# A change to a kernel

A Trainium2 kernel in raw Bass. Each change is traced through the code before it is run; then its result is given, and at the end why.

## The inputs

From the reference program:

~~~python
kernel_name = 'mk_xattn_seq_d1_seqx_r2_5eebc4'
~~~

The reference program's inputs, by name, type and shape:

~~~text
x: float32 [2, 2048, 512]
ctx_768: float32 [2, 77, 384]
mask_BxS2_if1: int32 [2, 77]
L0_xattn_Wq: float32 [512, 4096]
L0_xattn_Wk: float32 [384, 4096]
L0_xattn_Wv: float32 [384, 4096]
L0_xattn_Wo: float32 [4096, 512]
L0_xattn_gamma: float32 [512]
L0_xattn_beta: float32 [512]
~~~

## The kernel

This version passes the check below. Parts that the changes do not touch are left out, as marked.

~~~python
from contextlib import ExitStack
import concourse.bass as bass
from concourse import mybir
F32 = mybir.dt.float32
F32R = mybir.dt.float32r
I32 = mybir.dt.int32
ALU = mybir.AluOpType
ACT = mybir.ActivationFunctionType
AX_X = mybir.AxisListType.X
P = 128
BANK = 512
EPS = 1e-5
DMA_INC = 16
HALF_LOWEST = -3.0e38
PAD_FROM = 96
class Shapes:
    def __init__(self, x_tiles, ctx_t, w_proj, w_out, mask):
        self.tiles = x_tiles.shape[0]
        self.model_t = x_tiles.shape[2]
        self.model = self.model_t * P
        self.ctx_t = ctx_t.shape[1]
        self.toks = ctx_t.shape[2]
# ... lines 23 to 27 left out
        self.half = self.row // 2
# ... lines 29 to 33 left out
    def key_rows(self, j):
        return min(P, self.row - j * P)
def transposes_during(s):
    plan, j = [], 0
    for h in range(s.heads + 1):
        ready = []
        while j < s.key_t and j * P + s.key_rows(j) <= s.keys * h:
            ready += [(j, b) for b in range(s.batches)]
            j += 1
        plan.append(ready)
    return plan
def build(nc, x_tiles, x_rows, ctx_t, wk, wq_t, wv, wo, mask, gamma, beta, out):
    s = Shapes(x_tiles, ctx_t, wk, wo, mask)
    T, H, USES = s.tiles, s.heads, 2 * s.heads
    W_RING, XT_RING, X_RING, OUT_RING = 3, 2, 3, 3
    CHUNK = 2
    CHUNKS = T // CHUNK
    WARM_UP = 8
    FREE_VW = 3
    FULL_PROJ, FULL_OUT = 3, 2
    SPLIT_VALUES = (H, *range(H + 4, USES - 1))
    FULL_VALUES = (H + 2, H + 3, H + 4)
    NPAIRS = T // 2
    A11, A12, A22, S1, S2, S3, S4 = range(7)
    T1, T2, T4, T3 = range(4)
    PRODUCTS, SPLITS, COMBINED = 7, 4, 5
    KT = s.model_t // 2
    T_ORDER = (T1, T2, T3, T4)
    T_STEPS = {T1: 3, T2: 5, T3: 6, T4: 8}
    T_PARTS = [(n, b) for n in T_ORDER for b in range(s.batches)]
# ... lines 64 to 68 left out
    with ExitStack() as stack:
        def sb(name, shape, dt=F32):
            return stack.enter_context(nc.sbuf_tensor(name, shape, dt))
        def sem(name):
            return stack.enter_context(nc.semaphore(name))
# ... lines 74 to 77 left out
        beta_sb = sb("beta_sb", [P, s.model])
        mask_sb = sb("mask_sb", [P, s.toks], I32)
        mask_low = sb("mask_low", [P, s.toks])
        s1 = sb("s1", [P, s.half])
        minus_half = sb("minus_half", [P, 1])
        ones = nc.const_aps.tensor(1.0, [P, s.model], mybir.dt.bfloat16)
        with ExitStack() as late:
            def lt(name, shape, dt=F32):
                return late.enter_context(nc.sbuf_tensor(name, shape, dt))
            xo_lo0 = lt("xo_lo0", [P, 7, KT, P], F32R)
            x_sum = lt("x_sum", [P, 4, KT, P])
            xo_hi0 = lt("xo_hi0", [P, 7, KT, P], F32R)
            xo_lo1 = lt("xo_lo1", [P, 7, KT, P], F32R)
            lt("gap0", [P, 256])
            xo_hi1 = lt("xo_hi1", [P, 7, KT, P], F32R)
            lt("gap1", [P, 256])
            mask_bias = lt("mask_bias", [P, s.batches, s.half])
            lt("gap3", [P, P])
            x_in = [lt(f"x_in{n}", [P, CHUNK, s.model]) for n in range(X_RING)]
            xo_hi, xo_lo = [xo_hi0, xo_hi1], [xo_lo0, xo_lo1]
        with ExitStack() as raw:
            w_proj_sb = [raw.enter_context(nc.sbuf_tensor(f"w_proj{n}", [P, s.dim_t, s.ctx_t, P], F32))
                         for n in range(W_RING)]
            w_out_sb = [raw.enter_context(nc.sbuf_tensor(f"w_out{n}", [P, s.model_t, s.dim_t, P], F32))
                        for n in range(W_RING)]
        w_proj_lo = [sb(f"w_proj_lo{n}", [P, s.dim_t, s.ctx_t, P], F32R) for n in range(W_RING)]
        w_out_lo = [sb(f"w_out_lo{n}", [P, s.model_t, s.dim_t, P], F32R) for n in range(W_RING)]
        with ExitStack() as values:
            v_t0 = values.enter_context(nc.sbuf_tensor("v_t0", [P, s.dim_t, s.toks], F32))
            values.enter_context(nc.sbuf_tensor("gap6", [P, s.dim_t, s.toks], F32))
            v_t = [v_t0, values.enter_context(nc.sbuf_tensor("v_t1", [P, s.dim_t, s.toks], F32))]
        kv_t = [sb(f"kv_t{n}", [P, s.dim_t, 2 * s.toks], F32R) for n in range(2)]
        with ExitStack() as spare:
            t_tmp3 = spare.enter_context(nc.sbuf_tensor("t_tmp3", [P, KT, s.half], F32))
        rest = [sb(f"rest{n}", [P, 2, s.toks]) for n in range(2)]
        with ExitStack() as spare:
            t_tmp4 = [spare.enter_context(nc.sbuf_tensor(f"t_tmp4_{n}", [P, KT, s.half], F32)) for n in range(3)]
        w_out_hi1 = sb("w_out_hi1", [P, s.model_t, s.dim_t, P], F32R)
        a_hi = sb("a_hi", [P, s.model_t, s.batches, s.row], F32R)
        a_lo = sb("a_lo", [P, s.model_t, s.batches, s.row], F32R)
        w_proj_hi = []
        def vw_and_proj(name, n):
            with ExitStack() as early:
                early.enter_context(nc.sbuf_tensor(f"vw_first{n}", [P, FREE_VW, s.batches, s.model], F32R))
                w_proj_hi.append(early.enter_context(nc.sbuf_tensor(f"w_proj_hi{n}", [P, s.dim_t, s.ctx_t, P], F32R)))
            return sb(name, [P, s.key_t, s.batches, s.model], F32R)
        vw_hi = vw_and_proj("vw_hi", 0)
        vw_lo = vw_and_proj("vw_lo", 1)
        with ExitStack() as spare:
            t_tmp5 = [spare.enter_context(nc.sbuf_tensor(f"t_tmp5_{n}", [P, KT, s.half], F32)) for n in range(3)]
        xt_in = [sb(f"xt_in{n}", [P, CHUNK, s.model]) for n in range(XT_RING)]
        t_hi0 = sb("t_hi0", [P, 3, KT, s.half], F32R)
        t_lo0 = sb("t_lo0", [P, 3, KT, s.half], F32R)
        t_hi1 = sb("t_hi1", [P, 3, KT, s.half], F32R)
        t_hi, t_lo = [t_hi0, t_hi1], [t_lo0, t_lo1]
        c12 = sb("c12", [P, s.half])
        sb("gap2", [P, 288])
        prob1 = sb("prob1", [P, s.row])
        neg_max = [sb(f"neg_max{n}", [P, H]) for n in range(2)]
        sums = [sb(f"sums{n}", [P, H]) for n in range(2)]
        inv_sums = sb("inv_sums", [P, H])
        stats = sb("stats", [P, 1, 6])
        mean_var = [sb(f"mean_var{n}", [P, 2]) for n in range(2)]
        var_eps0 = sb("var_eps0", [P, 1])
        rstd0 = sb("rstd0", [P, 1])
        with nc.sbuf_tensor("w_out_hi0", [P, s.model_t, s.dim_t, P], F32R) as w_out_hi0, \
                nc.sbuf_tensor("vw_t", [P, s.model_t, s.batches, s.row], F32) as vw_t, \
                nc.sbuf_tensor("ctx_split", [P, s.ctx_t, 2 * s.toks], F32R) as ctx_split:
            w_out_hi = [w_out_hi0, w_out_hi1]
        c2 = sb("c2", [P, s.row])
        u2_w2 = sb("u2_w2", [P, 2, s.half])
        u2, w2 = u2_w2[:, 0, :], u2_w2[:, 1, :]
        prob = [sb("prob0", [P, s.row]), prob1]
        assert s.dim_t * s.toks == s.row
        kv_full = [prob1[:, :].rearrange("p (m k) -> p m k", m=s.dim_t),
                   t_tmp4[0][:, :, :].rearrange("p a n -> p (a n)").rearrange("p (m k) -> p m k", m=s.dim_t)]
        pt_hi = [sb(f"pt_hi{n}", [P, s.key_t, P], F32R) for n in range(2)]
        pt_lo = [sb(f"pt_lo{n}", [P, s.key_t, P], F32R) for n in range(2)]
        sb("gap5", [P, s.model])
        centred = [sb(f"centred{n}", [P, s.model]) for n in range(2)]
        out_sb = [sb(f"out_sb{n}", [P, s.model]) for n in range(OUT_RING)]
        var_eps = [var_eps0, sb("var_eps1", [P, 1])]
        rstd = [rstd0, sb("rstd1", [P, 1])]
        stats_last = sb("stats_last", [P, 2, 6])
        pairs = [stack.enter_context(nc.psum_tensor(f"pair{n}", [P, 2, 512], F32)) for n in range(4)]
        ps_scores = pairs[1::-1]
        bank_a, bank_b = ps_scores[0][:, 0, :], ps_scores[0][:, 1, :]
        bank_d, bank_e = ps_scores[1][:, 0, :], ps_scores[1][:, 1, :]
        ps_pt = pairs[2]
        pt_blocks = ps_pt[:, :, :].rearrange("p a n -> p (a n)")[:, 0:s.key_t * P]\
            .rearrange("p (j q) -> p j q", q=P)
        ps_out = pairs[3]
        ps_proj = pairs[0:2]
        ps_outp = pairs[2:4]
        def ps_vw(h, b):
            return (ps_proj[1] if h < H - 1 else ps_proj[0] if h < H else ps_outp[1])[:, b, :]
        ld_ctx, ld_mask, ld_gamma, ld_beta = sem("ld_ctx"), sem("ld_mask"), sem("ld_gamma"), sem("ld_beta")
        ld_first = [sem(f"ld_first{n}") for n in range(s.dim_t)]
        ld_second = [sem(f"ld_second{n}") for n in range(s.dim_t)]
        ld_third = [sem(f"ld_third{n}") for n in range(2)]
        ld_w_proj = [sem(f"ld_w_proj{n}") for n in range(W_RING)]
        ld_w_out = [sem(f"ld_w_out{n}") for n in range(W_RING)]
        ld_xt = [sem(f"ld_xt{n}") for n in range(XT_RING)]
        ld_x = [sem(f"ld_x{n}") for n in range(X_RING)]
        stored = [sem(f"stored{n}") for n in range(OUT_RING)]
        stored_last = sem("stored_last")
        pe_proj, pe_outp, pe_vw = sem("pe_proj"), sem("pe_outp"), sem("pe_vw")
        pe_pt, pe_out = sem("pe_pt"), sem("pe_out")
        pe_last, pe_prod = sem("pe_last"), sem("pe_prod")
        act_ctx_hi, act_p_hi, act_o_hi = sem("act_ctx_hi"), sem("act_p_hi"), sem("act_o_hi")
        act_kv_hi, act_a_hi, act_vw_t, act_vw_hi = sem("act_kv_hi"), sem("act_a_hi"), sem("act_vw_t"), sem("act_vw_hi")
        act_exp, act_pt_hi = sem("act_exp"), sem("act_pt_hi")
        act_scaled, act_t_hi, act_xo_hi, act_s1 = sem("act_scaled"), sem("act_t_hi"), sem("act_xo_hi"), sem("act_s1")
        act_x = sem("act_x")
        act_exp_a, act_seed, pe_open = sem("act_exp_a"), sem("act_seed"), sem("pe_open")
        dve_mask, dve_ctx_lo, dve_o_lo = sem("dve_mask"), sem("dve_ctx_lo"), sem("dve_o_lo")
        dve_kv_lo, dve_rest = sem("dve_kv_lo"), sem("dve_rest")
        dve_a_lo, dve_vw_lo = sem("dve_a_lo"), sem("dve_vw_lo")
        dve_max, dve_inv, dve_prob = sem("dve_max"), sem("dve_inv"), sem("dve_prob")
        dve_pt_lo, dve_resid, dve_stats, dve_mv = sem("dve_pt_lo"), sem("dve_resid"), sem("dve_stats"), sem("dve_mv")
        dve_ve, dve_rows, dve_t, dve_t_lo = sem("dve_ve"), sem("dve_rows"), sem("dve_t"), sem("dve_t_lo")
        dve_comb, dve_half_max = sem("dve_comb"), sem("dve_half_max")
        dve_vw_sum, dve_kv_sum = sem("dve_vw_sum"), sem("dve_kv_sum")
        dve_centred, dve_pad, dve_last = sem("dve_centred"), sem("dve_pad"), sem("dve_last")
        pool_const, pool_p_lo = sem("pool_const"), sem("pool_p_lo")
        pool_rstd, pool_out = sem("pool_rstd"), sem("pool_out")
        pool_sum, pool_xo_lo = sem("pool_sum"), sem("pool_xo_lo")
        LAST = T - 1
        COLS = s.model // 2
        last_ab = ps_scores[0][:, :, 0:COLS]
        def halves_of(t):
            return t.rearrange("p (a n) -> p a n", a=2)
        def use(n, ring):
            return DMA_INC * (n // ring + 1)
        def first(pair):
            return pair[:, :, 0:s.toks]
        def second(pair):
            return pair[:, :, s.toks:2 * s.toks]
        def by_batch(ap):
            return ap.rearrange("p m (b k) -> p m b k", b=s.batches)
        def head_cols(t, half, h):
            return t[:, 2 * half:2 * half + 2, :, h * s.keys:(h + 1) * s.keys]
        def tile_cols(w, m):
            return w[:, m, :, :]
        def half_cols(w, half):
            return w[:, 2 * half:2 * half + 2, :, :]
        def block_of(chunk, tile, half):
            cols = slice(half * KT * P, (half + 1) * KT * P)
            return xt_in[chunk % XT_RING][:, tile, cols].rearrange("p (k q) -> p k q", q=P)
        def right(a, b, half, cols):
            return a[:, half * KT:(half + 1) * KT, b, cols * s.half:(cols + 1) * s.half]
        def t_at(t, a, n, b):
            return right(a, b, 0, 1) if n == T3 else t[b][:, n, :, :]
        def whole(u):
            return u < FULL_PROJ or u in FULL_VALUES
        def whole_out(u):
            return u < FULL_OUT or (u >= H and u not in SPLIT_VALUES)
        def summed_kv(u):
            return whole_out(u) and not whole(u)
        def rounded_before(u):
            return sum(not whole(v) for v in range(u))
        def split_before(u):
            return sum(not whole_out(v) for v in range(u))
        def summed_before(u):
            return 2 * sum(not whole_out(v) for v in range(H, u))
        def value_of(u):
            return kv_full[u] if u < FULL_OUT else v_t[u % 2][:, :, :]
        def nth_product(p, n):
            return PRODUCTS * p + n
        def s3_done(p):
            return nth_product(p, 5 if p < 2 else 4)
        def c11_done(p):
            return nth_product(p, 4 if p < 2 else 5)
        def use_w_out(u):
            return use(u - (W_RING if u % W_RING == 0 else 0), W_RING)
        def use_w_proj(u):
            return use(u - (W_RING if u % W_RING < 2 else 0), W_RING)
        t_tmp = [[t_tmp5[0][:, :, :], prob1[:, :].rearrange("p (k n) -> p k n", k=KT), t_tmp4[0][:, :, :],
                  t_tmp4[2][:, :, :]],
                 [t_tmp5[1][:, :, :], t_tmp3[:, :, :], t_tmp4[1][:, :, :], t_tmp5[2][:, :, :]]]
        T_IN = {T1: 0, T2: 1, T4: 0, T3: 2}
        def right_steps(b):
            x, y, z, w = t_tmp[b]
            hi = [[right(a_hi, b, half, cols).bitcast(F32) for cols in range(2)] for half in range(2)]
            lo = [[right(a_lo, b, half, cols).bitcast(F32) for cols in range(2)] for half in range(2)]
            return [(z, hi[0][1], lo[0][1], ALU.add), (w, z, hi[0][0], ALU.subtract), (x, w, lo[0][0], ALU.subtract),
                    (w, hi[1][1], lo[1][1], ALU.add), (y, w, x, ALU.subtract),
                    (z, w, z, ALU.subtract),
                    (w, hi[1][0], y, ALU.subtract), (x, w, lo[1][0], ALU.add)]
        t_steps = [right_steps(b) for b in range(s.batches)]
        def steps_of(n):
            at = T_ORDER.index(n)
            return range(T_STEPS[T_ORDER[at - 1]] if at else 0, T_STEPS[n])
        def t_done(n, b):
            ahead = [part for part in T_PARTS if t_no[part] <= t_no[n, b]]
            return sum(len(steps_of(m)) for m, _ in ahead)
        def batch_of(p):
            return 2 * p // s.per_batch
# ... lines 276 to 278 left out
        def _(sp):
            xt_v = x_tiles.rearrange("t p k q -> p t (k q)")
            x_v = x_rows.rearrange("(t p) n -> p t n", p=P)
            def load_xt(c):
                if c < XT_RING:
                    sp.wait_ge(act_t_hi, len(T_PARTS))
                    sp.wait_ge(dve_t_lo, len(T_PARTS))
                else:
                    sp.wait_ge(act_xo_hi, SPLITS * (c - XT_RING + 1))
                    sp.wait_ge(pool_sum, 4 * (c - XT_RING + 1))
                    sp.wait_ge(pool_xo_lo, SPLITS * (c - XT_RING + 1))
                sp.dma_start(xt_in[c % XT_RING][:, :, :], xt_v[:, CHUNK * c:CHUNK * (c + 1), :])\
                  .then_inc(ld_xt[c % XT_RING], DMA_INC)
            def load_x(c):
                if c >= X_RING:
                    sp.wait_ge(dve_resid, CHUNK * (c - X_RING + 1))
                sp.dma_start(x_in[c % X_RING][:, :, :], x_v[:, CHUNK * c:CHUNK * (c + 1), :])\
                  .then_inc(ld_x[c % X_RING], DMA_INC)
# ... lines 297 to 308 left out
            def load_w_out(u):
                src = (wq_t, wo)[u // H][u % H]
                if u >= W_RING:
                    sp.wait_ge(pe_outp, 2 * (u - W_RING + 1))
                if u == 0:
                    for half in range(2):
                        sp.dma_start(half_cols(w_out_sb[0], half), half_cols(src, half)).then_inc(ld_third[half], DMA_INC)
                else:
                    sp.dma_start(w_out_sb[u % W_RING][:, :, :, :], src).then_inc(ld_w_out[u % W_RING], DMA_INC)
# ... lines 318 to 333 left out
            for i in range(T + OUT_RING):
# ... lines 335 to 338 left out
                t = i - OUT_RING
                if t == LAST:
                    sp.wait_ge(dve_last, 2)
                    sp.dma_start(out[t * P:(t + 1) * P, 0:COLS], out_sb[t % OUT_RING][:, 0:COLS])\
                      .then_inc(stored[t % OUT_RING], DMA_INC)
                elif t >= 0:
                    sp.wait_ge(pool_out, t + 1)
                    if t == LAST - 1:
                        sp.wait_ge(dve_last, 1)
                    sp.dma_start(out[t * P:(t + 1) * P, :], out_sb[t % OUT_RING][:, :])\
# ... lines 349 to 353 left out
        def _(pe):
            def short_product(pair, bank, w_hi, w_lo, moving, m, tiles):
                steps = [(w, n, k) for k in range(tiles) for w, n in ((w_hi, 2 * s.toks), (w_lo, s.toks))]
                steps[-2:] = steps[:-3:-1]
                for at, (w, n, k) in enumerate(steps):
                    mm = pe.matmul(pair[:, bank, 0:n], w[:, m, k, :], moving[:, k, 0:n],
                                   start=(at == 0), stop=(at == len(steps) - 1))
                return mm
            def full_product(pair, bank, w, moving, m, tiles):
                for k in range(tiles):
                    mm = pe.matmul(pair[:, bank, 0:s.toks], w[:, m, k, :], moving[:, k, 0:s.toks],
                                   start=(k == 0), stop=(k == tiles - 1))
                return mm
            def wait_kv(u, half):
                if summed_kv(u):
                    pe.wait_ge(dve_kv_sum, 2 * sum(summed_kv(v) for v in range(u)) + half + 1)
                elif whole_out(u):
                    pe.wait_ge(act_kv_hi, 2 * u + half + 1)
                else:
                    pe.wait_ge(dve_kv_lo, 2 * split_before(u) + half + 1)
# ... lines 374 to 400 left out
            def wait_out(u, half):
                if u < H:
                    pe.wait_ge(dve_a_lo, 2 * u + half + 1)
                elif whole_out(u):
                    pe.wait_ge(act_vw_t, 2 * (u - H) + half + 1)
                else:
                    pe.wait_ge(dve_vw_sum, summed_before(u) + half + 1)
# ... lines 408 to 453 left out
            def product(p, bank, left, right_hi, right_lo, begin=True):
                hi, lo = xo_hi[p % 2], xo_lo[p % 2]
                passes = [(hi, right_hi), (hi, right_lo), (lo, right_hi)]
                for k in range(KT):
                    for n, (xs, r) in enumerate(passes):
                        mm = pe.matmul(bank[:, 0:s.half], xs[:, left, k, :], r[:, k, :],
                                       start=(begin and k == 0 and n == 0),
                                       stop=(k == KT - 1 and n == len(passes) - 1),
                                       skip_group_check=not begin)
                mm.then_inc(pe_prod, 1)
            def open_bank_a():
                wait_kv(USES - 1, 1)
                pe.wait_ge(dve_vw_lo, sum(len(part) for part in plan[:H - 1]))
                pe.matmul(bank_a[:, 0:s.half], ones[:, 0:P], ones[:, 0:s.half], start=True, stop=True)\
                  .then_inc(pe_open, 1)
            def first_products(p):
                b = batch_of(p)
                if p == 0:
                    pe.wait_ge(act_t_hi, len(T_PARTS))
                    pe.wait_ge(dve_t_lo, len(T_PARTS))
                pe.wait_ge(act_seed, p + 1)
                pe.wait_ge(act_xo_hi, SPLITS * p + 1)
# ... lines 476 to 486 left out
            def product_on_a(p):
                b = batch_of(p)
                pe.wait_ge(act_s1, p + 1)
                product(p, bank_a, A12, right(a_hi, b, 1, 0), right(a_lo, b, 1, 0), False)
            def product_s3(p):
                b = batch_of(p)
                pe.wait_ge(act_xo_hi, SPLITS * p + 4)
                pe.wait_ge(pool_xo_lo, SPLITS * p + 3)
                pe.wait_ge(dve_comb, COMBINED * p + 1)
                product(p, bank_b, S3, t_at(t_hi, a_hi, T3, b), t_at(t_lo, a_lo, T3, b))
            def last_products(p):
                b = batch_of(p)
                pe.wait_ge(dve_comb, COMBINED * p + 2)
                product(p, bank_d, S4, right(a_hi, b, 1, 1), right(a_lo, b, 1, 1))
                pe.wait_ge(pool_xo_lo, SPLITS * p + 4)
                pe.wait_ge(dve_comb, COMBINED * p + 3)
                product(p, bank_b, A22, t_at(t_hi, a_hi, T4, b), t_at(t_lo, a_lo, T4, b), False)
            def transpose_prob(i):
                pe.wait_ge(dve_prob, i + 1)
                if i >= 1:
                    pe.wait_ge(dve_pt_lo, i)
                for j in range(s.key_t):
                    rows = s.key_rows(j)
                    mm = pe.transpose(ps_pt[0:rows, j // 4, (j % 4) * P:(j % 4 + 1) * P],
                                      prob[i % 2][:, j * P:j * P + rows], identity[:, :])
                mm.then_inc(pe_pt, 1)
# ... lines 513 to 525 left out
            def last_out_rows():
                b = LAST // s.per_batch
                pe.wait_ge(dve_pt_lo, LAST + 1)
                pe.wait_ge(act_x, 1)
                hi, lo = pt_hi[LAST % 2], pt_lo[LAST % 2]
                passes = [(hi, vw_hi), (hi, vw_lo), (lo, vw_hi)]
                for half in range(2):
                    cols = slice(half * COLS, (half + 1) * COLS)
                    for j in range(s.key_t):
                        for n, (ps, v) in enumerate(passes):
                            mm = pe.matmul(last_ab[:, half, :], ps[:, j, :], v[:, j, b, cols], start=False,
                                           stop=(j == s.key_t - 1 and n == len(passes) - 1), skip_group_check=True)
                    mm.then_inc(pe_last, 1)
# ... lines 539 to 583 left out
        def _(act):
# ... lines 585 to 588 left out
            def round_ctx():
                act.wait_ge(ld_ctx, DMA_INC)
                act.activation(ctx_split[:, :, 0:s.toks], ctx_sb[:, :, :], ACT.Copy).then_inc(act_ctx_hi, 1)
            def round_w_proj(u):
                act.wait_ge(ld_w_proj[u % W_RING], use_w_proj(u))
                if u >= FULL_PROJ + 2:
                    act.wait_ge(pe_proj, 2 * (u - 1))
                for half in range(2):
                    act.activation(half_cols(w_proj_hi[u % 2], half), half_cols(w_proj_sb[u % W_RING], half),
                                   ACT.Copy).then_inc(act_p_hi, 1)
            def round_w_out(u):
                act.wait_ge(ld_w_out[u % W_RING], use_w_out(u))
                if u > FULL_OUT:
                    act.wait_ge(pe_outp, 2 * (u - 1))
                for half in range(2):
                    act.activation(half_cols(w_out_hi[u % 2], half), half_cols(w_out_sb[u % W_RING], half),
                                   ACT.Copy).then_inc(act_o_hi, 1)
            def round_kv(u):
                if u >= 2:
                    act.wait_ge(pe_outp, 2 * (u - 1))
                to = value_of(u) if whole_out(u) else kv_t[u % 2]
                for half in range(2):
                    act.wait_ge(pe_proj, 2 * u + half + 1)
                    act.activation(to[:, 2 * half:2 * half + 2, 0:s.toks], first(ps_proj[half]),
                                   ACT.Copy, scale=kv_scale[u]).then_inc(act_kv_hi, 1)
            def take_out_product(u, half):
                act.wait_ge(pe_outp, 2 * u + half + 1)
                to, done = (a_hi, act_a_hi) if u < H else (vw_t, act_vw_t)
                act.activation(head_cols(to, half, u % H), by_batch(first(ps_outp[half])), ACT.Copy).then_inc(done, 1)
            def split_vw(h):
                for j, b in plan[h]:
                    rows = s.key_rows(j)
                    act.wait_ge(pe_vw, group_no[j, b] + 1)
                    if rows < P:
                        act.wait_ge(dve_pad, 2)
                    act.activation(vw_hi[0:rows, j, b, :], ps_vw(h, b)[0:rows, 0:s.model], ACT.Copy)\
                       .then_inc(act_vw_hi, 1)
            def seed(p):
                if p == 0:
                    act.wait_ge(pe_open, 1)
                    act.wait_ge(dve_rows, s.batches)
                else:
                    act.wait_ge(act_exp_a, p)
                act.activation(bank_a[:, 0:s.half], mask_bias[:, batch_of(p), :], ACT.Copy).then_inc(act_seed, 1)
            def exps_first(p):
                i = 2 * p
                act.wait_ge(dve_half_max, p + 1)
                for h in range(H):
                    if h == H // 2:
# ... lines 638 to 640 left out
                        act.wait_ge(dve_max, i + 1)
                    at = h % (H // 2) * s.keys
                    src = (bank_a if h < H // 2 else c12)[:, at:at + s.keys]
                    e = act.activation(prob[i % 2][:, h * s.keys:(h + 1) * s.keys], src, ACT.Exp,
                                       bias=neg_max[i % 2][:, h:h + 1], accum_out=sums[i % 2][:, h:h + 1])
                e.then_inc(act_exp, 1)
            def exps_second(p):
                i = 2 * p + 1
                act.wait_ge(dve_max, i + 1)
                for h in range(H):
                    cols = slice(h * s.keys, (h + 1) * s.keys)
                    e = act.activation(prob[i % 2][:, cols], c2[:, cols], ACT.Exp,
                                       bias=neg_max[i % 2][:, h:h + 1], accum_out=sums[i % 2][:, h:h + 1])
                e.then_inc(act_exp, 1)
            def round_t(n, b):
                act.wait_ge(dve_t, t_done(n, b))
                act.activation(t_at(t_hi, a_hi, n, b), t_tmp[b][T_IN[n]], ACT.Copy).then_inc(act_t_hi, 1)
            def round_blocks(p):
# ... lines 659 to 670 left out
            def round_sums(p):
                act.wait_ge(pool_sum, 4 * p + 2)
                act.activation(xo_hi[p % 2][:, S1:S2 + 1, :, :], x_sum[:, 0:2, :, :], ACT.Copy).then_inc(act_xo_hi, 1)
                act.wait_ge(pool_sum, 4 * p + 4)
                act.activation(xo_hi[p % 2][:, S3:S4 + 1, :, :], x_sum[:, 2:4, :, :], ACT.Copy).then_inc(act_xo_hi, 1)
            def copy_s1(p):
                act.wait_ge(pe_prod, PRODUCTS * p + 1)
                if p > 0:
                    act.wait_ge(dve_comb, COMBINED * (p - 1) + 1)
                act.activation(s1[:, :], bank_a[:, 0:s.half], ACT.Copy).then_inc(act_s1, 1)
            def split_pt(i):
                act.wait_ge(pe_pt, i + 1)
                if i >= 2:
                    act.wait_ge(pe_out, i - 1)
                act.activation(pt_hi[i % 2][:, :, :], pt_blocks, ACT.Copy).then_inc(act_pt_hi, 1)
            def scale(i):
                c = centred[i % 2][:, :]
                act.wait_ge(pool_rstd, i + 1)
                act.wait_ge(dve_centred, i + 1)
                act.activation(c, c, ACT.Copy, scale=rstd[i % 2][:, 0:1]).then_inc(act_scaled, 1)
            def scale_first_half(i):
                c = centred[i % 2][:, 0:COLS]
                act.wait_ge(pool_rstd, i + 1)
                act.wait_ge(dve_centred, i + 1)
                act.activation(c, c, ACT.Copy, scale=rstd[i % 2][:, 0:1]).then_inc(act_scaled, 1)
            def last_x():
                c = LAST // CHUNK
                act.wait_ge(ld_x[c % X_RING], use(c, X_RING))
                act.wait_ge(act_exp_a, NPAIRS)
                act.wait_ge(dve_comb, COMBINED * NPAIRS)
                act.activation(last_ab, halves_of(x_in[c % X_RING][:, LAST % CHUNK, :]), ACT.Copy).then_inc(act_x, 1)
            round_ctx()
            round_kv(0)
# ... lines 704 to 763 left out
            act.wait_ge(dve_last, 3)
            act.dma_start(out[LAST * P:T * P, COLS:s.model], out_sb[LAST % OUT_RING][:, COLS:s.model])\
               .then_inc(stored_last, DMA_INC)
        @block.vector
        def _(dve):
            def split_ctx():
                dve.wait_ge(act_ctx_hi, 1)
                dve.tensor_tensor(ctx_split[:, :, s.toks:2 * s.toks], ctx_sb[:, :, :],
                                  ctx_split[:, :, 0:s.toks].bitcast(F32), ALU.subtract).then_inc(dve_ctx_lo, 1)
            def bias_of_mask():
                dve.wait_ge(ld_mask, DMA_INC)
                dve.tensor_scalar(mask_low[:, :], mask_sb[:, :], 0.0, HALF_LOWEST, ALU.is_equal, ALU.mult)\
                   .then_inc(dve_mask, 1)
            def split_w_out(u):
                for half in range(2):
                    dve.wait_ge(act_o_hi, 2 * split_before(u) + half + 1)
                    dve.tensor_tensor(half_cols(w_out_lo[u % W_RING], half), half_cols(w_out_sb[u % W_RING], half),
                                      half_cols(w_out_hi[u % 2], half).bitcast(F32), ALU.subtract)\
                       .then_inc(dve_o_lo, 1)
            rests = [0]
            def next_rest():
                rests[0] += 1
                return rest[rests[0] % 2]
            def split_kv(u):
                if u > H and not whole(u):
                    dve.wait_ge(dve_t_lo, t_no[T2, 1])
                for half in range(2):
                    tiles = kv_t[u % 2][:, 2 * half:2 * half + 2, :]
# ... lines 792 to 802 left out
                    dve.scalar_tensor_tensor(out=tiles[:, :, s.toks:2 * s.toks], in0=second(ps_proj[half]),
                                             scalar=kv_scale[u], in1=r[:, :, :], op0=ALU.mult, op1=ALU.add)\
                       .then_inc(dve_kv_lo, 1)
            def add_kv(u):
                for half in range(2):
                    values = value_of(u)[:, 2 * half:2 * half + 2, :]
                    dve.wait_ge(act_kv_hi, 2 * u + half + 1)
                    dve.tensor_tensor(values, second(ps_proj[half]), values, ALU.add).then_inc(dve_kv_sum, 1)
            def take_out_product(u, half):
                pair = ps_outp[half]
# ... lines 813 to 816 left out
                else:
# ... lines 818 to 821 left out
                    dve.wait_ge(dve_rest, rests[0])
                    dve.tensor_tensor(head_cols(a_lo, half, u), by_batch(second(pair)), r, ALU.add)\
                       .then_inc(dve_a_lo, 1)
            def add_out_product(u, half):
                cols = head_cols(vw_t, half, u - H)
                dve.wait_ge(act_vw_t, 2 * (u - H) + half + 1)
                dve.tensor_tensor(cols, by_batch(second(ps_outp[half])), cols, ALU.add).then_inc(dve_vw_sum, 1)
            def split_vw(h, batches=range(s.batches)):
                for j, b in plan[h]:
                    if b not in batches:
                        continue
                    rows = s.key_rows(j)
                    dve.wait_ge(act_vw_hi, group_no[j, b] + 1)
                    if rows < P:
                        dve.wait_ge(dve_pad, 2)
                    dve.tensor_tensor(vw_lo[0:rows, j, b, :], ps_vw(h, b)[0:rows, 0:s.model],
                                      vw_hi[0:rows, j, b, :].bitcast(F32), ALU.subtract).then_inc(dve_vw_lo, 1)
            def clear_pad(v):
                dve.wait_ge(pe_proj, 2 * USES)
                dve.memset(v[PAD_FROM:P, s.key_t - 1, :, :].bitcast(F32), 0.0).then_inc(dve_pad, 1)
            def bias_rows():
                dve.wait_ge(pe_outp, 2 * (USES - 1))
                dve.wait_ge(dve_mask, 1)
                for b in range(s.batches):
                    low = mask_low[:, b * s.keys:(b + 1) * s.keys].unsqueeze(1).to_broadcast([P, H // 2, s.keys])
                    dve.tensor_tensor(mask_bias[:, b, :].rearrange("p (h k) -> p h k", h=H // 2), low, low, ALU.add)\
                       .then_inc(dve_rows, 1)
            def right_sum(n, b):
                if n == T1:
                    dve.wait_ge(dve_a_lo, 2 * H)
                elif n == T4:
                    dve.wait_ge(act_t_hi, t_no[T1, b])
                    dve.wait_ge(dve_t_lo, t_no[T1, b])
                done = t_done(n, b) - len(steps_of(n))
                for k in steps_of(n):
                    to, x, y, op = t_steps[b][k]
                    if done:
                        dve.wait_ge(dve_t, done)
                    dve.tensor_tensor(to, x, y, op).then_inc(dve_t, 1)
                    done += 1
            def split_t(n, b):
                dve.wait_ge(act_t_hi, t_no[n, b])
                dve.tensor_tensor(t_at(t_lo, a_lo, n, b), t_tmp[b][T_IN[n]],
                                  t_at(t_hi, a_hi, n, b).bitcast(F32), ALU.subtract).then_inc(dve_t_lo, 1)
            def combine_first(p):
                add_u2(p)
                add_w2(p)
            def add_u2(p):
                dve.wait_ge(pe_prod, PRODUCTS * p + 2)
                dve.wait_ge(act_s1, p + 1)
                if p > 0:
                    dve.wait_ge(dve_comb, COMBINED * p)
                dve.tensor_tensor(u2, bank_b[:, 0:s.half], s1[:, :], ALU.add).then_inc(dve_comb, 1)
            def add_w2(p):
                dve.wait_ge(pe_prod, PRODUCTS * p + 3)
                dve.wait_ge(dve_comb, COMBINED * p + 1)
                dve.tensor_tensor(w2, bank_d[:, 0:s.half], u2, ALU.add).then_inc(dve_comb, 1)
            def combine_c22(p):
                dve.wait_ge(pe_prod, s3_done(p))
                dve.wait_ge(dve_comb, COMBINED * p + 2)
                if p > 0:
                    dve.wait_ge(act_exp, 2 * p)
                dve.tensor_tensor(c2[:, s.half:s.row], bank_b[:, 0:s.half], w2, ALU.add).then_inc(dve_comb, 1)
            def max_of(to, src, heads):
                return dve.tensor_reduce(to, src.rearrange("p (h k) -> p h k", h=heads), AX_X, ALU.max, negate=True)
            def max_c11(p):
                a = 2 * p
                dve.wait_ge(pe_prod, c11_done(p))
                if p > 0:
                    dve.wait_ge(act_exp, a - 1)
                max_of(neg_max[a % 2][:, 0:H // 2], bank_a[:, 0:s.half], H // 2).then_inc(dve_half_max, 1)
            def combine_c12(p):
                a = 2 * p
                dve.wait_ge(pe_prod, PRODUCTS * p + 6)
                dve.tensor_tensor(c12[:, :], bank_d[:, 0:s.half], w2, ALU.add).then_inc(dve_comb, 1)
                dve.wait_ge(dve_comb, COMBINED * p + 4)
                max_of(neg_max[a % 2][:, H // 2:H], c12[:, :], H // 2).then_inc(dve_max, 1)
            def combine_c21(p):
                a = 2 * p
                dve.wait_ge(pe_prod, PRODUCTS * p + 7)
                dve.tensor_tensor(c2[:, 0:s.half], bank_b[:, 0:s.half], u2, ALU.add).then_inc(dve_comb, 1)
                dve.wait_ge(dve_comb, COMBINED * p + 5)
                dve.wait_ge(act_exp, a)
                max_of(neg_max[(a + 1) % 2][:, :], c2[:, :], H).then_inc(dve_max, 1)
            def normalise(i):
                inv = bank_e[:, 0:H]
                dve.wait_ge(act_exp, i + 1)
                if i > 0:
                    dve.wait_ge(dve_prob, i)
                dve.reciprocal(inv, sums[i % 2][:, :]).then_inc(dve_inv, 1)
                dve.wait_ge(dve_inv, i + 1)
                by_head = prob[i % 2][:, :].rearrange("p (h k) -> p h k", h=H)
                dve.tensor_tensor(by_head, by_head, inv.unsqueeze(2).to_broadcast([P, H, s.keys]),
                                  ALU.mult).then_inc(dve_prob, 1)
            def split_pt(i):
                dve.wait_ge(act_pt_hi, i + 1)
                dve.tensor_tensor(pt_lo[i % 2][:, :, :], pt_blocks, pt_hi[i % 2][:, :, :].bitcast(F32),
                                  ALU.subtract).then_inc(dve_pt_lo, 1)
            def residual(i):
                c = i // CHUNK
                dve.wait_ge(pe_out, i + 1)
                dve.wait_ge(ld_x[c % X_RING], use(c, X_RING))
                dve.wait_ge(dve_centred, i)
                if i == 0:
                    dve.wait_ge(ld_gamma, DMA_INC)
                y = ps_out[:, i % 2, 0:s.model]
                dve.tensor_tensor(y, ps_out[:, i % 2, 0:s.model], x_in[c % X_RING][:, i % CHUNK, :], ALU.add)\
                   .then_inc(dve_resid, 1)
            def layer_norm(i):
                moments(i)
                centre(i, ps_out[:, i % 2, 0:s.model])
            def moments(i):
                y = ps_out[:, i % 2, 0:s.model]
                dve.wait_ge(dve_resid, i + 1)
                dve.bn_stats(stats[:, 0, :], y).then_inc(dve_stats, 1)
                dve.wait_ge(dve_stats, i + 1)
                mv = mean_var[i % 2]
                dve.bn_aggr(mv[:, :], stats[:, 0, :]).then_inc(dve_mv, 1)
                add_eps(i)
            def add_eps(i):
                mv = mean_var[i % 2]
                dve.wait_ge(dve_mv, i + 1)
                if i >= 2:
                    dve.wait_ge(pool_rstd, i - 1)
                dve.tensor_scalar(var_eps[i % 2][:, :], mv[:, 1:2], EPS, None, ALU.add).then_inc(dve_ve, 1)
            def centre(i, y):
                mv = mean_var[i % 2]
                if i >= 2:
                    dve.wait_ge(pool_out, i - 1)
                dve.scalar_tensor_tensor(out=centred[i % 2][:, :], in0=y, scalar=mv[:, 0:1], in1=gamma_sb[:, :],
                                         op0=ALU.subtract, op1=ALU.mult).then_inc(dve_centred, 1)
            def finish(i, cols):
                last = i % OUT_RING
                dve.wait_ge(pool_rstd, i + 1)
                dve.wait_ge(dve_centred, i + 1)
                dve.wait_ge(stored[last], DMA_INC * (i // OUT_RING))
                dve.scalar_tensor_tensor(out=out_sb[last][:, cols], in0=centred[i % 2][:, cols],
                                         scalar=rstd[i % 2][:, 0:1], in1=beta_sb[:, cols], op0=ALU.mult,
                                         op1=ALU.add).then_inc(dve_last, 1)
            def last_moments(half):
                dve.wait_ge(pe_last, half + 1)
                dve.bn_stats(stats_last[:, half, :], last_ab[:, half, :]).then_inc(dve_stats, 1)
            def last_centre():
                mv = mean_var[LAST % 2]
                dve.wait_ge(dve_stats, LAST + 2)
                dve.bn_aggr(mv[:, :], stats_last[:, :, :]).then_inc(dve_mv, 1)
                add_eps(LAST)
                dve.wait_ge(pool_out, LAST - 1)
                dve.scalar_tensor_tensor(out=halves_of(centred[LAST % 2][:, :]), in0=last_ab, scalar=mv[:, 0:1],
                                         in1=halves_of(gamma_sb[:, :]), op0=ALU.subtract, op1=ALU.mult)\
                   .then_inc(dve_centred, 1)
            split_ctx()
            bias_of_mask()
            for u in range(USES):
                if u + 1 < USES and not whole_out(u + 1):
                    split_kv(u + 1)
                elif u + 1 < USES and summed_kv(u + 1):
                    add_kv(u + 1)
                if u == H:
                    right_sum(T1, 0)
                if u < H:
                    take_out_product(u, 0)
                    if not whole_out(u + 1):
                        split_w_out(u + 1)
                    take_out_product(u, 1)
                    continue
                if u == USES - 2:
                    clear_pad(vw_hi)
                if not whole_out(u):
                    add_out_product(u, 0)
                if u == USES - 2:
                    clear_pad(vw_lo)
                if u == USES - 1:
                    bias_rows()
                split_vw(u - H)
                if u + 1 < USES and not whole_out(u + 1):
                    split_w_out(u + 1)
                if not whole_out(u):
                    add_out_product(u, 1)
                if u == H:
                    right_sum(T1, 1)
                    for n in (T2, T3):
                        for b in range(s.batches):
                            right_sum(n, b)
                elif u == H + 1:
                    for n in (T1, T2, T3):
                        for b in range(s.batches):
                            split_t(n, b)
                    right_sum(T4, 0)
                elif u == H + 2:
                    right_sum(T4, 1)
                    for b in range(s.batches):
                        split_t(T4, b)
            add_u2(0)
            split_vw(H, [0])
            add_w2(0)
            max_c11(0)
            combine_c22(0)
            combine_c12(0)
            combine_c21(0)
            split_vw(H, [1])
            normalise(0)
            combine_first(1)
            max_c11(1)
            combine_c22(1)
            split_pt(0)
            normalise(1)
            combine_c12(1)
            combine_c21(1)
            normalise(2)
            residual(0)
            split_pt(1)
            moments(0)
            for p in range(2, NPAIRS):
                a = 2 * p
                if p == 2:
                    normalise(a - 1)
                    combine_first(p)
                    split_pt(a - 2)
                    centre(0, ps_out[:, 0, 0:s.model])
                else:
                    combine_first(p)
                    normalise(a - 1)
                    split_pt(a - 2)
                residual(a - 3)
                moments(a - 3)
                combine_c22(p)
                max_c11(p)
                centre(a - 3, ps_out[:, (a - 3) % 2, 0:s.model])
                combine_c12(p)
                split_pt(a - 1)
                combine_c21(p)
                normalise(a)
                residual(a - 2)
                moments(a - 2)
                if p == NPAIRS - 1:
                    normalise(a + 1)
                    split_pt(a)
                centre(a - 2, ps_out[:, (a - 2) % 2, 0:s.model])
            residual(T - 3)
            layer_norm(T - 3)
            split_pt(T - 1)
            residual(T - 2)
            layer_norm(T - 2)
            last_moments(0)
            finish(LAST - 1, slice(COLS, s.model))
            last_moments(1)
            last_centre()
            finish(LAST, slice(0, COLS))
            finish(LAST, slice(COLS, s.model))
        @block.gpsimd
        def _(pool):
            pool.memset(minus_half[:, :], -0.5)
            pool.memset(identity[:, :], 0.0).then_inc(pool_const, 1)
            pool.wait_ge(pool_const, 1)
            pool.affine_select(out=identity[:, :], in_=identity[:, :], compare_op=ALU.not_equal, fill=1.0, base=0,
                               pattern=[[-1, P]], channel_multiplier=1).then_inc(pool_const, 1)
            pool.wait_ge(pool_const, 2)
            def inverse_deviation(i):
                pool.wait_ge(dve_ve, i + 1)
                if i >= 2:
                    pool.wait_ge(act_scaled, i - 1)
                pool.tensor_tensor(rstd[i % 2][:, :], var_eps[i % 2][:, :], minus_half[:, :], ALU.pow).then_inc(pool_rstd, 1)
            def shift(i):
                pool.wait_ge(act_scaled, i + 1)
                if i >= OUT_RING:
                    pool.wait_ge(stored[i % OUT_RING], DMA_INC * (i // OUT_RING))
                pool.tensor_tensor(out_sb[i % OUT_RING][:, :], centred[i % 2][:, :], beta_sb[:, :], ALU.add)\
                    .then_inc(pool_out, 1)
            def shift_first_half(i):
                pool.wait_ge(act_scaled, i + 1)
                pool.wait_ge(stored[i % OUT_RING], DMA_INC * (i // OUT_RING))
                pool.tensor_tensor(out_sb[i % OUT_RING][:, 0:COLS], centred[i % 2][:, 0:COLS], beta_sb[:, 0:COLS],
                                   ALU.add).then_inc(pool_out, 1)
            def block_sums(p):
                c = p
                a11, a12 = block_of(c, 0, 0), block_of(c, 0, 1)
                a21, a22 = block_of(c, 1, 0), block_of(c, 1, 1)
                sum1, sum2, sum3, sum4 = [x_sum[:, n, :, :] for n in range(4)]
                pool.wait_ge(ld_xt[c % XT_RING], use(c, XT_RING))
                if p == 0:
                    pool.wait_ge(pe_proj, 2 * (USES - 2))
                else:
                    pool.wait_ge(act_xo_hi, SPLITS * p)
                    pool.wait_ge(pool_xo_lo, SPLITS * p)
                pool.tensor_tensor(sum1, a21, a22, ALU.add).then_inc(pool_sum, 1)
                pool.wait_ge(pool_sum, 4 * p + 1)
                pool.tensor_tensor(sum2, sum1, a11, ALU.subtract).then_inc(pool_sum, 1)
                pool.tensor_tensor(sum3, a11, a21, ALU.subtract).then_inc(pool_sum, 1)
                pool.wait_ge(pool_sum, 4 * p + 2)
                pool.tensor_tensor(sum4, a12, sum2, ALU.subtract).then_inc(pool_sum, 1)
            def split_block(p, block, count, rounded):
                c = p
                if p >= 2:
                    pool.wait_ge(pe_prod, PRODUCTS * (p - 1))
                elif p == 1:
                    pool.wait_ge(pe_outp, 2 * USES)
                else:
                    pool.wait_ge(pe_proj, 2 * USES)
                pool.wait_ge(act_xo_hi, SPLITS * p + rounded)
                src = xt_in[c % XT_RING][:, 0, :].rearrange("p (b k q) -> p b k q", b=2, q=P) if count == 2 \
                    else block_of(c, 1, 1).unsqueeze(1)
                blocks = slice(block, block + count)
                pool.tensor_tensor(xo_lo[p % 2][:, blocks, :, :], src, xo_hi[p % 2][:, blocks, :, :].bitcast(F32),
                                   ALU.subtract).then_inc(pool_xo_lo, 1)
            def split_sums(p, block, rounded):
                pool.wait_ge(act_xo_hi, SPLITS * p + rounded)
                blocks, at = slice(block, block + 2), block - S1
                pool.tensor_tensor(xo_lo[p % 2][:, blocks, :, :], x_sum[:, at:at + 2, :, :],
                                   xo_hi[p % 2][:, blocks, :, :].bitcast(F32), ALU.subtract).then_inc(pool_xo_lo, 1)
            for u in (v for v in range(USES) if not whole(v)):
                for half in range(2):
                    pool.wait_ge(act_p_hi, 2 * rounded_before(u) + half + 1)
                    pool.tensor_tensor(half_cols(w_proj_lo[u % W_RING], half), half_cols(w_proj_sb[u % W_RING], half),
                                       half_cols(w_proj_hi[u % 2], half).bitcast(F32), ALU.subtract)\
                        .then_inc(pool_p_lo, 1)
            block_sums(0)
            split_block(0, A11, 2, 1)
            split_sums(0, S1, 3)
            split_sums(0, S3, 4)
            split_block(0, A22, 1, 2)
            pool.wait_ge(ld_beta, DMA_INC)
            for p in range(NPAIRS):
                a = 2 * p
# ... lines 1146 to 1161 left out
            for i in range(T - 4, T):
                inverse_deviation(i)
                if i < LAST - 1:
                    shift(i)
                elif i < LAST:
                    shift_first_half(i)
def kernel(x, ctx_768, mask_BxS2_if1, L0_xattn_Wq, L0_xattn_Wk, L0_xattn_Wv, L0_xattn_Wo, L0_xattn_gamma,
# ... lines 1169 to 1172 left out
    batches, queries, model = x.shape
# ... lines 1174 to 1177 left out
    def by_partition(w):
        w = np.asarray(w)
        return w.reshape(w.shape[0] // P, P, heads, dim // P, P).transpose(2, 1, 3, 0, 4)
    def tall(w):
        w = np.asarray(w)
        return w.reshape(heads, dim // P, P, w.shape[1] // P, P).transpose(0, 2, 3, 1, 4)
# ... lines 1184 to 1197 left out
    aps = {n: nc.dram_tensor(n, a.shape, mybir.dt.from_np(a.dtype), kind="ExternalInput").ap()
           for n, a in arrays.items()}
    out = nc.dram_tensor("out", (batches * queries, model), F32, kind="ExternalOutput").ap()
# ... lines 1201 to 1204 left out
~~~

## The check

Each version is built for the chip and then run in the instruction-level simulator with its race detector on. The run must end, and the outputs must be finite and agree with the reference within bounds. A version can fail by a data race, a semaphore race, a deadlock, NaN or inf, wrong values, a read of memory that it has not written, or a refusal by the build. The simulator fills memory that was never written with NaN and refuses most reads of bytes that still belong to an earlier tile. The race detector takes semaphore waits and drains, with what follows from them, as order. Queue order serves between TensorE's matmuls and transposes, except in the row-tile case below; on another engine it does not order a compute instruction's write after an earlier compute instruction's read, whatever the distance. It also counts as data races, when nothing orders them, two engines on one PSUM bank and 32-partition quadrant, reads included; two matmuls from different row tiles of one tiling mode into one bank and quadrant; and two Pool instructions in which different Q7 cores both read or both write the same 16 partitions, the cores being counted from each operand's start partition. A wait on an engine's compute instruction covers its earlier compute instructions. Most reads of SBUF or PSUM bytes last written under another tensor's name are refused, padding included.

## Change 1, to the kernel above

~~~diff
--- before.py
+++ after.py
@@ -136,9 +136,8 @@
         neg_max = [sb(f"neg_max{n}", [P, H]) for n in range(2)]
         sums = [sb(f"sums{n}", [P, H]) for n in range(2)]
         inv_sums = sb("inv_sums", [P, H])
-        stats = sb("stats", [P, 1, 6])
+        stats = sb("stats", [P, 15])
         mean_var = [sb(f"mean_var{n}", [P, 2]) for n in range(2)]
-        var_eps0 = sb("var_eps0", [P, 1])
         rstd0 = sb("rstd0", [P, 1])
         with nc.sbuf_tensor("w_out_hi0", [P, s.model_t, s.dim_t, P], F32R) as w_out_hi0, \
                 nc.sbuf_tensor("vw_t", [P, s.model_t, s.batches, s.row], F32) as vw_t, \
@@ -156,9 +155,7 @@
         sb("gap5", [P, s.model])
         centred = [sb(f"centred{n}", [P, s.model]) for n in range(2)]
         out_sb = [sb(f"out_sb{n}", [P, s.model]) for n in range(OUT_RING)]
-        var_eps = [var_eps0, sb("var_eps1", [P, 1])]
         rstd = [rstd0, sb("rstd1", [P, 1])]
-        stats_last = sb("stats_last", [P, 2, 6])
         pairs = [stack.enter_context(nc.psum_tensor(f"pair{n}", [P, 2, 512], F32)) for n in range(4)]
         ps_scores = pairs[1::-1]
         bank_a, bank_b = ps_scores[0][:, 0, :], ps_scores[0][:, 1, :]
@@ -195,7 +192,7 @@
         dve_a_lo, dve_vw_lo = sem("dve_a_lo"), sem("dve_vw_lo")
         dve_max, dve_inv, dve_prob = sem("dve_max"), sem("dve_inv"), sem("dve_prob")
         dve_pt_lo, dve_resid, dve_stats, dve_mv = sem("dve_pt_lo"), sem("dve_resid"), sem("dve_stats"), sem("dve_mv")
-        dve_ve, dve_rows, dve_t, dve_t_lo = sem("dve_ve"), sem("dve_rows"), sem("dve_t"), sem("dve_t_lo")
+        pool_eps, dve_rows, dve_t, dve_t_lo = sem("pool_eps"), sem("dve_rows"), sem("dve_t"), sem("dve_t_lo")
         dve_comb, dve_half_max = sem("dve_comb"), sem("dve_half_max")
         dve_vw_sum, dve_kv_sum = sem("dve_vw_sum"), sem("dve_kv_sum")
         dve_centred, dve_pad, dve_last = sem("dve_centred"), sem("dve_pad"), sem("dve_last")
@@ -933,19 +930,18 @@
             def moments(i):
                 y = ps_out[:, i % 2, 0:s.model]
                 dve.wait_ge(dve_resid, i + 1)
-                dve.bn_stats(stats[:, 0, :], y).then_inc(dve_stats, 1)
+                if i == 0:
+                    dve.wait_ge(pool_eps, 1)
+                dve.bn_stats(stats[:, 6:12], y).then_inc(dve_stats, 1)
                 dve.wait_ge(dve_stats, i + 1)
-                mv = mean_var[i % 2]
-                dve.bn_aggr(mv[:, :], stats[:, 0, :]).then_inc(dve_mv, 1)
-                add_eps(i)
-            def add_eps(i):
+                aggregate(i, stats[:, 6:15])
+            def aggregate(i, parts):
+                if i >= 2:
+                    dve.wait_ge(pool_rstd, i - 1)
+                dve.bn_aggr(mean_var[i % 2][:, :], parts).then_inc(dve_mv, 1)
+            def centre(i, y):
                 mv = mean_var[i % 2]
                 dve.wait_ge(dve_mv, i + 1)
-                if i >= 2:
-                    dve.wait_ge(pool_rstd, i - 1)
-                dve.tensor_scalar(var_eps[i % 2][:, :], mv[:, 1:2], EPS, None, ALU.add).then_inc(dve_ve, 1)
-            def centre(i, y):
-                mv = mean_var[i % 2]
                 if i >= 2:
                     dve.wait_ge(pool_out, i - 1)
                 dve.scalar_tensor_tensor(out=centred[i % 2][:, :], in0=y, scalar=mv[:, 0:1], in1=gamma_sb[:, :],
@@ -960,12 +956,12 @@
                                          op1=ALU.add).then_inc(dve_last, 1)
             def last_moments(half):
                 dve.wait_ge(pe_last, half + 1)
-                dve.bn_stats(stats_last[:, half, :], last_ab[:, half, :]).then_inc(dve_stats, 1)
+                dve.bn_stats(stats[:, 6 * half:6 * half + 6], last_ab[:, half, :]).then_inc(dve_stats, 1)
             def last_centre():
                 mv = mean_var[LAST % 2]
                 dve.wait_ge(dve_stats, LAST + 2)
-                dve.bn_aggr(mv[:, :], stats_last[:, :, :]).then_inc(dve_mv, 1)
-                add_eps(LAST)
+                aggregate(LAST, stats[:, :])
+                dve.wait_ge(dve_mv, LAST + 1)
                 dve.wait_ge(pool_out, LAST - 1)
                 dve.scalar_tensor_tensor(out=halves_of(centred[LAST % 2][:, :]), in0=last_ab, scalar=mv[:, 0:1],
                                          in1=halves_of(gamma_sb[:, :]), op0=ALU.subtract, op1=ALU.mult)\
@@ -1077,11 +1073,13 @@
             pool.affine_select(out=identity[:, :], in_=identity[:, :], compare_op=ALU.not_equal, fill=1.0, base=0,
                                pattern=[[-1, P]], channel_multiplier=1).then_inc(pool_const, 1)
             pool.wait_ge(pool_const, 2)
+            pool.memset(stats[:, 12:14], 0.0)
+            pool.memset(stats[:, 14:15], s.model * EPS).then_inc(pool_eps, 1)
             def inverse_deviation(i):
-                pool.wait_ge(dve_ve, i + 1)
+                pool.wait_ge(dve_mv, i + 1)
                 if i >= 2:
                     pool.wait_ge(act_scaled, i - 1)
-                pool.tensor_tensor(rstd[i % 2][:, :], var_eps[i % 2][:, :], minus_half[:, :], ALU.pow).then_inc(pool_rstd, 1)
+                pool.tensor_tensor(rstd[i % 2][:, :], mean_var[i % 2][:, 1:2], minus_half[:, :], ALU.pow).then_inc(pool_rstd, 1)
             def shift(i):
                 pool.wait_ge(act_scaled, i + 1)
                 if i >= OUT_RING:
~~~

### Trace

1. The diff, hunk by hunk.
- Hunk 1: `stats` goes from [P, 1, 6] to [P, 15]; `var_eps0` is dropped. Later SBUF addresses may move.
- Hunk 2: the `var_eps` list, `var_eps1` and `stats_last` are dropped.
- Hunk 3: semaphore `dve_ve` is replaced by `pool_eps`.
- Hunk 4: `moments` writes `stats[:, 6:12]` and aggregates `stats[:, 6:15]`; `add_eps` is removed; the `pool_rstd` wait moves in front of `bn_aggr`; the `dve_mv` wait moves into `centre`.
- Hunk 5: `last_moments(half)` writes `stats[:, 6*half:6*half+6]`; `last_centre` aggregates all 15 columns and waits on `dve_mv`.
- Hunk 6: two Pool memsets fill `stats[:, 12:15]`; `inverse_deviation` waits on `dve_mv` and reads `mean_var[i % 2][:, 1:2]`.

2. First writes. Columns 12:14 get 0.0 and column 14 gets `s.model * EPS`, both on Pool; the second memset increments `pool_eps`. `moments(0)` waits `pool_eps >= 1` on DVE, and a wait on an engine's compute instruction covers its earlier compute instructions, so both memsets precede the first `bn_aggr`. The two memsets write disjoint columns over all 128 partitions, each Q7 core on the same 16 partitions in both. Columns 6:12 are written by `bn_stats` before each aggregate. Columns 0:6 are first written in `last_moments(0)` and read only in `last_centre`. Every read has a writer under the name `stats`.

3. Is `stats` overlaid by a setup tensor? It is allocated through `sb` before the `with` block that holds `w_out_hi0`, `vw_t` and `ctx_split`, so those start after it. The scoped tensors before it (`t_tmp5` and others) end below `xt_in`, `t_hi0` and `prob1`. The early Pool memset lands on bytes of its own.

4. Addresses. `stats` grows from 24 to 60 bytes; `var_eps0` frees 4. Everything after `rstd0` may move by a few tens of bytes, but the scoped `w_out_hi0`/`vw_t`/`ctx_split` block and `c2`, `u2_w2`, `prob0`, `pt_hi` and the rest start from the same point, so their overlaps keep their relative offsets. The removed `var_eps1` and `stats_last` come after `out_sb`; only `rstd1` moves down. The growth of `stats` is small, less than what the removed tensors free, and the total cannot be formed.

5. `mean_var` against Pool. `aggregate(i)` writes slot i % 2 after `pool_rstd >= i - 1`, the count reached by `inverse_deviation(i - 2)`, the last Pool reader of that slot. For i = 2 the wait is 1. Pool reads slot i % 2 after `dve_mv >= i + 1`; `dve_mv` still rises once per tile. Both directions are ordered. No new cycle arises: the same wait stood one DVE instruction later in `add_eps`.

6. `mean_var` against DVE. `centre(i)` now waits `dve_mv >= i + 1` before reading `mv[:, 0:1]`. The overwrite by `aggregate(i + 2)` follows `residual(i + 2)`, which waits `dve_centred >= i + 2`, so `centre(i)` is complete. For the last tile, `residual(T - 2)` waits `dve_centred >= T - 2`, which is `centre(T - 3)`, the last reader of slot LAST % 2. That closes the slot reuse.

7. What went with `add_eps`? It held `dve.wait_ge(dve_mv, i + 1)` directly after each `bn_aggr`, so the DVE queue stood still until the aggregate had read `stats`. That wait now sits in `centre(i)`. The question is whether every later `bn_stats` into `stats[:, 6:12]` has a `centre` in front of it.

8. Tiles 0 and 1. The order is `moments(0)`, then at p = 2 `normalise(3)`, `combine_first(2)`, `split_pt(2)`, `centre(0, ...)`, `residual(1)`, `moments(1)`. `centre(0)` waits `dve_mv >= 1` before `bn_stats(1)`. Ordered.

9. A middle trip, p = 3, a = 6: `residual(3)` waits `dve_centred >= 3`, that is `centre(2)`, which waited `dve_mv >= 3`; `moments(3)` follows. `centre(3)` waits `dve_mv >= 4` before `residual(4)` and `moments(4)`. Each write of columns 6:12 follows the completed aggregate of the previous tile.

10. The tail. `layer_norm(T - 3)` and `layer_norm(T - 2)` each end in `centre`; `centre(T - 2)` waits `dve_mv >= T - 1`, the aggregate of tile T - 2. `last_moments(1)` overwrites columns 6:12 after that wait in the DVE stream. `last_centre` waits `dve_stats >= LAST + 2`: tiles 0 to T - 2 give T - 1 increments, the two halves bring T + 1 = LAST + 2. The count matches, and `dve_mv >= LAST + 1` = T is reached by the final aggregate before `mv[:, 0:1]` is read. No unordered access to `stats` remains.

11. `rstd`. `inverse_deviation` keeps its `act_scaled >= i - 1` wait; the writers and readers of `rstd` are unchanged. Its operands are SBUF fp32 [P, 1] slices at element-aligned addresses, legal on Pool. Its new input `mean_var` starts at partition 0, like the other Pool operands, so no Q7 cores cross.

12. Operand shape of `bn_aggr`. The passing code feeds it 6 and 12 columns; the change feeds it 9 and 15. The Trainium skill does not say what widths the instruction takes or how the six `bn_stats` values are laid out. The change's constants imply triples of (count, mean, count × variance), two per `bn_stats`; 9 and 15 are whole triples but not whole groups of six. A builder that demands groups of six would refuse; no printed line decides this.

13. Arithmetic under that layout. The added triple is (0, 0, model × EPS). If the aggregate weights by count, the mean is sum(n·m)/N, untouched by a zero count, and the variance is (sum of the third entries + sum n·(m − mean)²)/N, which gains model × EPS / N. N is `s.model` for a normal tile, and two halves of `COLS = s.model // 2` also give `s.model`. The result is var + EPS, which is what `var_eps` held.

14. The alternative. If the aggregate first divides each third entry by its own count, the triple gives model × EPS / 0 = inf, and NaN once weighted by 0. If it averages groups without weights, the extra zero mean scales the mean by 2/3 and the values are wrong. If empty groups are skipped, EPS is lost, a 1e-5 shift on the variance of a residual sum, probably within bounds. The Trainium skill does not say which holds. The printed constants fit the weighted form exactly.

15. Weighing. Every synchronisation point closes on a printed line; the most exposed one is the reuse of `stats[:, 6:12]` in `last_moments(1)`, closed by `dve.wait_ge(dve_mv, i + 1)` in `centre(T - 2)`. No fault is certain. The open risks rank as: NaN or wrong values from the zero-count triple, then a refusal of the 9-column operand. Both rest on instruction behaviour not printed, so the forecast is a pass with moderate confidence.

Verdict before the run: it passes the check (chance of passing: 62 in 100).

### Result

The version passed the check. It also gave the right result on a Trainium2 chip.

## Why change 1 passed

A near version failed with a data race:

~~~text
RaceCondition: Single-core race (core 0)
WRITE(ctx_split) without proper synchronization with prior op WRITE(stats_last) which is Pool instruction #10, but this WRITE is only synchronized with Pool instructions through #4.
Prior Instruction I-5186 :  PL Memset out=[dt.float32@stats_last_set+12:[[15, 128], [1, 2]]] mode=Const constant=0 
Current Instruction I-3916 : DVE TensorTensor wait:S[act_ctx_hi]>=1 out=[dt.float32r@ctx_split_set+154:[[924, 128], [308, 3], [1, 154]]] in=[dt.float32@ctx_sb_set:[[462, 128], [1, 462]], dt.float32@ctx_split_set:[[924, 128], [308, 3], [1, 154]]] op=AluOpType.subtract  update:S[dve_ctx_lo]++1
~~~

From that version to this one (the hunks that bear on the fault; one other is left out):

~~~diff
--- before.py
+++ after.py
@@ -137,5 +137,5 @@
         sums = [sb(f"sums{n}", [P, H]) for n in range(2)]
         inv_sums = sb("inv_sums", [P, H])
-        stats = sb("stats", [P, 9])
+        stats = sb("stats", [P, 15])
         mean_var = [sb(f"mean_var{n}", [P, 2]) for n in range(2)]
         rstd0 = sb("rstd0", [P, 1])
@@ -157,5 +157,4 @@
         out_sb = [sb(f"out_sb{n}", [P, s.model]) for n in range(OUT_RING)]
         rstd = [rstd0, sb("rstd1", [P, 1])]
-        stats_last = sb("stats_last", [P, 15])
         pairs = [stack.enter_context(nc.psum_tensor(f"pair{n}", [P, 2, 512], F32)) for n in range(4)]
         ps_scores = pairs[1::-1]
@@ -958,9 +957,9 @@
             def last_moments(half):
                 dve.wait_ge(pe_last, half + 1)
-                dve.bn_stats(stats_last[:, 6 * half:6 * half + 6], last_ab[:, half, :]).then_inc(dve_stats, 1)
+                dve.bn_stats(stats[:, 6 * half:6 * half + 6], last_ab[:, half, :]).then_inc(dve_stats, 1)
             def last_centre():
                 mv = mean_var[LAST % 2]
                 dve.wait_ge(dve_stats, LAST + 2)
-                aggregate(LAST, stats_last)
+                aggregate(LAST, stats[:, :])
                 dve.wait_ge(dve_mv, LAST + 1)
                 dve.wait_ge(pool_out, LAST - 1)
@@ -1075,8 +1074,6 @@
                                pattern=[[-1, P]], channel_multiplier=1).then_inc(pool_const, 1)
             pool.wait_ge(pool_const, 2)
-            for parts, at in ((stats, 6), (stats_last, 12)):
-                pool.memset(parts[:, at:at + 2], 0.0)
-            pool.memset(stats[:, 8:9], s.model * EPS)
-            pool.memset(stats_last[:, 14:15], s.model * EPS).then_inc(pool_eps, 1)
+            pool.memset(stats[:, 12:14], 0.0)
+            pool.memset(stats[:, 14:15], s.model * EPS).then_inc(pool_eps, 1)
             def inverse_deviation(i):
                 pool.wait_ge(dve_mv, i + 1)
~~~

The riskiest new access is the pair of Pool memsets at kernel start, ordered only after `pool_const`. They are safe only on bytes that no setup tensor shares.

The deciding rule comes from the code, and the message confirms it. A tensor allocated after the scoped `with` block that holds `w_out_hi0`, `vw_t` and `ctx_split` can reuse their bytes. `stats = sb("stats", [P, 15])` stands before that block and stays live, so `ctx_split` starts above it.

The near version also set constants in `stats_last`, allocated after the block. I-5186 (`stats_last_set+12`, 2 elements) is the memset of columns 12:14. I-3916 is the write to `ctx_split[:, :, s.toks:2 * s.toks]` in `split_ctx`. It waits only on `act_ctx_hi` and is synchronized with Pool through #4, while the memset is #10. On a chip either write could land last (not run).

The original kernel also allocated `stats_last` after the block. Its first write was in `last_moments`, behind `dve.wait_ge(pe_last, half + 1)`, long after setup.

This version drops `stats_last` and points the memsets and `last_moments` at `stats`. The resulting reuse of columns 6:12 is ordered by `dve.wait_ge(dve_mv, i + 1)` in `centre`.

The trace in hindsight. Step 3 decided it, though step 15 ranked the reuse of `stats[:, 6:12]` as most exposed.

Step 3 holds one false clause: `t_tmp5` and others "end below `xt_in`". The scope of `t_tmp5` closes just before `xt_in` is allocated, so the two overlap; `load_xt` waits on `act_t_hi` and `dve_t_lo` first. That the earlier scoped tensors end below `stats` rested on shapes left out of `__init__`.

Step 13 rested on a guessed triple layout. The result settles step 12: 9 and 15 columns build. It settles step 14 in part: no NaN, no scaled mean, on the chip too. Whether EPS is really added stays open, since 1e-5 likely hides within the bounds.

To carry over. When a change adds an early constant write to an SBUF tensor that used to be first written late, check whether that tensor is allocated after a closed scope whose tensors are still in use at that time. The write is safe from that scope's tensors if its tensor is allocated before the scope and stays live, if its bytes are not shared with them, or if the write waits for the scope's last user.
